# A change to a kernel

A Trainium2 kernel in Tile for eight cores. Each change is traced through the code before it is run; then its result is given, and at the end why.

## The inputs

From the reference program:

~~~python
kernel_name = 'mk_seq_preln_d1_jaxref_r8_c281ae'
~~~

The reference program's inputs, by name, type and shape, before any split over the cores:

~~~text
L0_attn_hidden_states: bfloat16 [16, 512, 128]
L0_attn_Wq: bfloat16 [128, 128]
L0_attn_bq: bfloat16 [128]
L0_attn_Wk: bfloat16 [128, 128]
L0_attn_bk: bfloat16 [128]
L0_attn_Wv: bfloat16 [128, 128]
L0_attn_bv: bfloat16 [128]
L0_attn_Wo: bfloat16 [128, 128]
L0_attn_bo: bfloat16 [128]
L0_attn_rel_bias: bfloat16 [32, 16]
L0_ffn_W1: bfloat16 [8, 128, 512]
L0_ffn_b1: bfloat16 [8, 512]
L0_ffn_W2: bfloat16 [8, 512, 128]
L0_ffn_b2: bfloat16 [8, 128]
L0_ffn_Wg: bfloat16 [128, 8]
L0_ffn_bg: bfloat16 [8]
~~~

## The kernel

This version passes the check below.

~~~python
import ml_dtypes
import numpy as np
from concourse import mybir
F32 = mybir.dt.float32
BF16 = mybir.dt.bfloat16
I32 = mybir.dt.int32
U32 = mybir.dt.uint32
ALU = mybir.AluOpType
ACT = mybir.ActivationFunctionType
P = 128
NB = 2
S = 512
D = 128
H = 16
HD = 8
E = 8
F = 512
KT = 4
G = 4
NBUCK = 32
BW = 188
WLEN = 320
BUCKET_START = [0, 1, 2, 3, 4, 5, 6, 7, 8, 9, 10, 11, 12, 13, 14, 15, 16, 18, 20, 21, 23, 25, 27, 30,
                32, 35, 39, 42, 46, 50, 54, 59]
KROWS = 15
BAND_LO, BAND_HI = 1e-11, 1e11
REC_LO, REC_HI = 1e-30, 1e17
CW = P + 8 + WLEN + 2 * KT * E
SCALE = float(1.0 / np.sqrt(HD))
EPS = 1e-5
W = "L0_attn_"
X = "L0_ffn_"
def input_shard_spec():
    return {"L0_attn_hidden_states": (("core_a", "core_b", "hbm"), None, None)}
def constants():
    ident = np.eye(P, dtype=np.float32)
    row = np.arange(P) % 32
    pos = np.arange(S)
    mk = np.zeros((P, S), np.float32)
    mq = np.zeros((P, S), np.float32)
    mk[row < 8] = 1.0
    mq[row < 8] = 1.0
    for m in range(3):
        for base in (8, 11):
            mk[row == base + m] = (pos // P == m + 1).astype(np.float32)
            mq[row == base + m] = (pos < P * (m + 1)).astype(np.float32)
    mk[row == 14] = 1.0
    cols = np.zeros((P, 8), np.float32)
    cols[:, 0] = (row >= 8) & (row < 11)
    cols[:, 1] = (row >= 11) & (row < 14)
    cols[:, 2] = row == 14
    cols[:, 3] = (row >= 8) & (row < 14)
    onehot = np.zeros((P, WLEN), np.float32)
    for xx in range(WLEN):
        rp = max(xx - 127, 0)
        bk = max(i for i in range(NBUCK) if BUCKET_START[i] <= rp)
        onehot[bk, xx] += 1.0
        onehot[NBUCK - 1, xx] -= 1.0
    iota = np.tile(np.arange(E, dtype=np.float32), (P, KT))
    half = np.tile(np.where(np.arange(E) % 2 == 0, 1.0, 0.5), (P, KT))
    return np.concatenate([ident, cols, onehot, iota, half, mk, mq], axis=1).astype(ml_dtypes.bfloat16)
def kernel(tc, ins, outs):
    nc = tc.nc
    out = outs[0]
    x_in = ins[W + "hidden_states"]
    v, sc, pe, gp = nc.vector, nc.scalar, nc.tensor, nc.gpsimd
    cnp = constants()
    ctab = nc.inline_tensor(cnp, name="consts")
    from contextlib import ExitStack
    with ExitStack() as st:
        cp = st.enter_context(tc.sbuf_pool(name="cp", bufs=1))
        wk = st.enter_context(tc.sbuf_pool(name="wk", bufs=2))
        big = st.enter_context(tc.psum_pool(name="big", bufs=3))
        small = st.enter_context(tc.psum_pool(name="small", bufs=2))
        dr = st.enter_context(tc.tile_pool(name="dr", bufs=1, space=nc_dram()))
        cs = cp.tile([P, CW], BF16, name="cs")
        masks = cp.tile([P, 2 * S], BF16, name="masks")
        x_sb = [cp.tile([P, KT, D], BF16, name=f"x{b}") for b in range(NB)]
        x_pm = [cp.tile([P, KT, D], BF16, name=f"xp{b}") for b in range(NB)]
        rb = cp.tile([NBUCK, H], BF16, name="rb")
        wqk = cp.tile([P, 2, D], BF16, name="wqk")
        bqk8 = cp.tile([8, 32], BF16, name="bqk8")
        wv = cp.tile([P, D], BF16, name="wv")
        wo = cp.tile([P, D], BF16, name="wo")
        rows = cp.tile([P, 2, D], BF16, name="rows")
        w10 = cp.tile([P, E, F], BF16, name="w10")
        wg0 = cp.tile([P, E], BF16, name="wg0")
        w1 = cp.tile([P, E, F], BF16, name="w1")
        w2 = cp.tile([P, E, KT, D], BF16, name="w2")
        wg = cp.tile([P, E], BF16, name="wg")
        b2 = cp.tile([E, D], BF16, name="b2")
        def load_x(b, hf, eng):
            eng.dma_start(out=x_sb[b][:, 2 * hf:2 * hf + 2, :],
                          in_=x_in[b].rearrange("(t p) d -> p t d", p=P)[:, 2 * hf:2 * hf + 2, :])
        load_x(0, 0, nc.sync)
        load_x(0, 1, nc.scalar)
        nc.sync.dma_start(out=cs[:], in_=ctab[:, 0:CW])
        nc.scalar.dma_start(out=rb[:], in_=ins[W + "rel_bias"][:, :])
        nc.scalar.dma_start(out=wqk[:, 0, :], in_=ins[W + "Wq"][:, :])
        nc.scalar.dma_start(out=wqk[:, 1, :], in_=ins[W + "Wk"][:, :])
        nc.sync.dma_start(out=bqk8[0:4, :], in_=ins[W + "bq"][:].rearrange("(g i) -> g i", g=G))
        nc.sync.dma_start(out=bqk8[4:8, :], in_=ins[W + "bk"][:].rearrange("(g i) -> g i", g=G))
        nc.sync.dma_start(out=masks[:], in_=ctab[:, CW:CW + 2 * S])
        ident = cs[:, 0:P]
        ccols = cs[:, P:P + 8]
        onehot = cs[0:NBUCK, P + 8:P + 8 + WLEN]
        o = P + 8 + WLEN
        iota = cs[:, o:o + KT * E].rearrange("p (t e) -> p t e", e=E)
        halfm = cs[:, o + KT * E:o + 2 * KT * E].rearrange("p (t e) -> p t e", e=E)
        mk = masks[:, 0:S]
        mq = masks[:, S:2 * S]
        sc.preload_act_table_set("exp_and_others")
        wpad = cp.tile([P, 2, G, P], BF16, name="wpad")
        gp.memset(wpad[:], 0.0)
        mhalf = cp.tile([P, KT], F32, name="mhalf")
        gp.memset(mhalf[:], -0.5)
        bpad = cp.tile([8, 4, 32], BF16, name="bpad")
        gp.memset(bpad[:], 0.0)
        va = [cp.tile([P, KT, H, 32], BF16, name=f"va{b}") for b in range(NB)]
        def vpad(b):
            gp.memset(va[b][:, :, :, HD:32], 0.0)
            gp.memset(va[b][:, :, :, HD:HD + 1], 1.0)
        rbx = cp.tile([NBUCK, G, 4, 32], BF16, name="rbx")
        gp.tensor_copy(out=rbx[:], in_=rb[:].rearrange("b (g i) -> b g i", g=G).unsqueeze(3).to_broadcast([NBUCK, G, 4, 32]))
        def pads():
            for t in range(2):
                gp.tensor_copy(out=wpad[:, t].rearrange("p g (i r) -> p g i r", r=32)[:, :, :, 0:HD],
                               in_=wqk[:, t].rearrange("p (g i j) -> p g i j", g=G, i=4))
            gp.tensor_copy(out=bpad[:, :, 0:HD], in_=bqk8[:].rearrange("a (i j) -> a i j", j=HD))
        eb = cp.tile([P, H, BW], BF16, name="eb")
        cvec = cp.tile([P, 2, G], F32, name="cvec")
        def relbias():
            wps = small.tile([H, WLEN], F32, name="sm")
            pe.matmul(wps[:], lhsT=rb[:], rhs=onehot, start=True, stop=True)
            wexp = cp.tile([H, WLEN], BF16, name="wexp")
            sc.activation(wexp[:], wps[:], ACT.Exp, scale=8.0)
            relb["wexp"] = wexp
            wdr = dr.tile([H, WLEN], BF16, name="wdr")
            nc.scalar.dma_start(out=wdr[:], in_=wexp[:])
            for q in range(4):
                (nc.sync if q % 2 else nc.scalar).dma_start(out=eb[:, 4 * q:4 * q + 4, :], in_=toep_ap(wdr, BW)[:, 4 * q:4 * q + 4, :])
        bad = cp.tile([P, 3], F32, name="bad")
        flag = [cp.tile([1, 1], I32, name=f"flag{b}") for b in range(NB)]
        ones = cp.tile([P, 1], F32, name="ones")
        def good(src, lo, hi, dst, shape):
            a = wk.tile(shape, F32, name="good")
            v.tensor_scalar(out=a[:], in0=src, scalar1=lo, scalar2=None, op0=ALU.is_ge)
            v.scalar_tensor_tensor(out=a[:], in0=src, scalar=hi, in1=a[:], op0=ALU.is_le, op1=ALU.mult)
            v.reduce_sum(out=dst, in_=a[:], axis=mybir.AxisListType.X)
            v.tensor_scalar(out=dst, in0=dst, scalar1=-1.0, scalar2=float(shape[1]), op0=ALU.mult, op1=ALU.add)
        def check_band():
            v.memset(bad[:], 0.0)
            v.memset(ones[:], 1.0)
            good(relb["wexp"][:], BAND_LO, BAND_HI, bad[0:H, 1:2], [H, WLEN])
        def check_sums(b):
            good(recs[:, b].rearrange("p t h -> p (t h)"), REC_LO, REC_HI, bad[:, 2 * b:2 * b + 1], [P, KT * H])
        def check_flag(b):
            ps = small.tile([1, 2], F32, name="sm")
            pe.matmul(ps[:], lhsT=ones[:], rhs=bad[:, b:b + 2], start=True, stop=True)
            tot = wk.tile([1, 1], F32, name="tot")
            v.reduce_sum(out=tot[:], in_=ps[:], axis=mybir.AxisListType.X)
            v.tensor_scalar(out=flag[b][:], in0=tot[:], scalar1=0.5, scalar2=None, op0=ALU.is_ge)
        relb = {}
        def columns():
            rps = small.tile([P, G, NBUCK], F32, name="sm")
            for g in range(G):
                pe.matmul(rps[:, g, :], lhsT=rbx[:, g].rearrange("b i r -> b (i r)"), rhs=ident[0:NBUCK, 0:NBUCK], start=True, stop=True)
            bps = small.tile([P, 2, G], F32, name="sm")
            pe.matmul(bps[:].rearrange("p t g -> p (t g)"), lhsT=bpad[:].rearrange("a i r -> a (i r)"), rhs=ident[0:8, 0:8], start=True, stop=True)
            ccf = cp.tile([P, 8], F32, name="ccf")
            v.tensor_copy(out=ccf[:], in_=ccols)
            cc = cp.tile([P, G], F32, name="cc")
            r31 = cp.tile([P, G], F32, name="r31")
            chi = cp.tile([P, G], BF16, name="chi")
            cl = cp.tile([P, G], F32, name="cl")
            v.tensor_scalar(out=r31[:], in0=rps[:, :, NBUCK - 1], scalar1=8.0 / SCALE, scalar2=None, op0=ALU.mult)
            v.tensor_scalar(out=cvec[:, 0, :], in0=bps[:, 0, :], scalar1=ccf[:, 3:4], scalar2=None, op0=ALU.add)
            v.scalar_tensor_tensor(out=cc[:], in0=rps[:, :, 0], scalar=8.0 / SCALE, in1=r31[:], op0=ALU.mult, op1=ALU.subtract)
            v.tensor_scalar(out=cvec[:, 1, :], in0=bps[:, 1, :], scalar1=ccf[:, 2:3], scalar2=None, op0=ALU.add)
            v.tensor_copy(out=chi[:], in_=cc[:])
            v.tensor_tensor(out=cl[:], in0=cc[:], in1=chi[:], op=ALU.subtract)
            v.scalar_tensor_tensor(out=cvec[:, 1, :], in0=chi[:], scalar=ccf[:, 0:1], in1=cvec[:, 1, :], op0=ALU.mult, op1=ALU.add)
            v.scalar_tensor_tensor(out=cvec[:, 1, :], in0=cl[:], scalar=ccf[:, 1:2], in1=cvec[:, 1, :], op0=ALU.mult, op1=ALU.add)
        def loads2():
            nc.sync.dma_start(out=wv[:], in_=ins[W + "Wv"][:, :])
            nc.sync.dma_start(out=rows[:, 0, :], in_=bc(ins[W + "bv"]))
            load_x(1, 0, nc.sync)
            load_x(1, 1, nc.sync)
        def loads3():
            nc.sync.dma_start(out=wo[:], in_=ins[W + "Wo"][:, :])
            nc.sync.dma_start(out=rows[:, 1, :], in_=bc(ins[W + "bo"]))
            nc.sync.dma_start(out=x_pm[0][:], in_=x_in[0].rearrange("(p t) d -> p t d", t=KT))
            nc.sync.dma_start(out=wg[:], in_=ins[X + "Wg"][:, :])
            nc.sync.dma_start(out=wg0[:], in_=ins[X + "Wg"][0:1, :].to_broadcast([P, E]))
            nc.sync.dma_start(out=b2[:], in_=ins[X + "b2"][:, :])
        def loadw1(q):
            es = slice(2 * q, 2 * q + 2)
            nc.sync.dma_start(out=w1[:, es, :], in_=ins[X + "W1"][es].rearrange("e d f -> d e f"))
            nc.sync.dma_start(out=w10[:, es, :], in_=ins[X + "W1"][es].rearrange("e d f -> d e f")[0:1].to_broadcast([P, 2, F]))
        def loadw2(e):
            nc.sync.dma_start(out=w2[:, e], in_=ins[X + "W2"][e].rearrange("(t p) d -> p t d", p=P))
        def loadxp1():
            nc.sync.dma_start(out=x_pm[1][:], in_=x_in[1].rearrange("(p t) d -> p t d", t=KT))
        def rstd_of(var, n, nm):
            y = wk.tile([P, n], F32, name="y" + nm)
            gp.tensor_scalar(out=y[:], in0=var, scalar1=EPS, scalar2=None, op0=ALU.add)
            gp.tensor_tensor(out=y[:], in0=y[:], in1=mhalf[:, 0:n], op=ALU.pow)
            return y
        def stats(src, nm):
            st6 = wk.tile([P, KT, 6], F32, name="st" + nm)
            mv = wk.tile([P, KT, 2], F32, name="mv" + nm)
            for t in range(KT):
                v.bn_stats(out=st6[:, t, :], in_=src[:, t, :])
            for t in range(KT):
                v.bn_aggr(out=mv[:, t, :], in_=st6[:, t, :])
            return mv, rstd_of(mv[:, :, 1], KT, nm)
        def transpose4(src, dst, add):
            tp = small.tile([P, KT, P], BF16, name="sm")
            for t in range(KT):
                pe.transpose(tp[:, t, :], src[:, t, :], ident)
            flat = tp[:].rearrange("p t q -> p (t q)")
            if add:
                v.tensor_scalar(out=dst, in0=flat, scalar1=add, scalar2=None, op0=ALU.add)
            else:
                v.tensor_copy(out=dst, in_=flat)
        xT = [cp.tile([P, S], BF16, name=f"xT{b}") for b in range(NB)]
        qa = [[cp.tile([P, S], BF16, name=f"qa{b}{g}") for g in range(G)] for b in range(NB)]
        ka = [[cp.tile([P, S], BF16, name=f"ka{b}{g}") for g in range(G)] for b in range(NB)]
        lnt = {}
        def ln1a(b):
            lnt[b] = stats(x_sb[b], "a")
        def ln1b(b):
            mv, y = lnt[b]
            xh = wk.tile([P, KT, D], BF16, name="xh")
            for t in range(KT):
                v.tensor_scalar(out=xh[:, t, :], in0=x_sb[b][:, t, :], scalar1=mv[:, t, 0:1], scalar2=y[:, t:t + 1],
                                op0=ALU.subtract, op1=ALU.mult)
            lnt[b] = xh
        def ln1c(b):
            transpose4(lnt[b], xT[b][:], None)
        def qk(b, g, t):
            ps = small.tile([P, S], F32, name="sm")
            pe.matmul(ps[:], lhsT=wpad[:, t, g, :], rhs=xT[b][:] if t == 0 else rev(xT[b], 0, KT), start=True, stop=True)
            dst, m = ((qa, mq), (ka, mk))[t]
            v.scalar_tensor_tensor(out=dst[b][g][:], in0=m, scalar=cvec[:, t, g:g + 1], in1=ps[:], op0=ALU.mult, op1=ALU.add)
        kz = [[cp.tile([P, S], BF16, name=f"kz{s}{o}") for o in range(2)] for s in range(2)]
        def kzero():
            for s in range(2):
                for o in range(2):
                    gp.memset(kz[1 - s][o][:], 0.0)
        def kspread(b, g):
            for i in range(4):
                nc.sync.dma_start(out=kz[g % 2][i % 2][32 * i:32 * i + 32, :], in_=ka[b][g][32 * i:32 * i + 32, :])
        xrev = [cp.tile([P, S], BF16, name=f"xr{b}") for b in range(NB)]
        def vrev(b):
            v.tensor_copy(out=xrev[b][:].rearrange("p (t k) -> p t k", k=P), in_=rev(xT[b], 0, KT))
        def vproj(b):
            ps = small.tile([P, KT, D], F32, name="sm")
            for t in range(KT):
                pe.matmul(ps[:, t, :], lhsT=xrev[b][:, t * P:(t + 1) * P], rhs=wv[:], start=True, stop=True)
            for t in range(KT):
                v.tensor_tensor(out=va[b][:, t, :, 0:HD], in0=ps[:, t, :].rearrange("p (h j) -> p h j", j=HD),
                                in1=rows[:, 0, :].rearrange("p (h j) -> p h j", j=HD), op=ALU.add)
        ctx = [cp.tile([P, KT, D], BF16, name=f"ctx{b}") for b in range(NB)]
        recs = cp.tile([P, NB, KT, H], F32, name="recs")
        ptiles = {}
        spsum = {}
        def score_mm(b, g, kt, pr):
            if kt == 0 and pr == 0:
                ptiles[b, g] = wk.tile([P, KT, 4, S], BF16, name="pt", bufs=3)
            ps = big.tile([P, 2, S], F32, name="bg")
            spsum[b, g, kt, pr] = ps
            for j in range(2):
                i = 2 * j + pr
                if b == 0 and g < 2:
                    pe.matmul(ps[:, j, :], lhsT=ka[b][g][32 * i:32 * i + KROWS, kt * P:(kt + 1) * P],
                              rhs=qa[b][g][32 * i:32 * i + KROWS, :], start=True, stop=True)
                else:
                    pe.matmul(ps[:, j, :], lhsT=kz[g % 2][pr][64 * j:64 * j + 64, kt * P:(kt + 1) * P],
                              rhs=qa[b][g][64 * j:64 * j + 64, :], start=True, stop=True)
        def score_exp(b, g, kt, pr):
            pt = ptiles[b, g]
            sc.activation(pt[:, kt, pr::2, :], spsum.pop((b, g, kt, pr))[:], ACT.Exp, scale=SCALE)
            if pr == 1:
                w = min(BW, S - kt * P)
                band = pt[:, kt, :, kt * P:kt * P + w]
                (v if (b, g) == (1, 3) and kt % 2 or b == 0 and kt == 3 else gp).tensor_tensor(out=band, in0=band, in1=eb[:, 4 * g:4 * g + 4, 0:w], op=ALU.mult)
        cus = {}
        def pva(b, g, hf):
            pt = ptiles[b, g]
            ps = small.tile([P, 2 * P], F32, name="sm")
            for kt in range(KT):
                for i in range(4):
                    pe.matmul(ps[32 * i:32 * i + 32, :], lhsT=va[b][:, kt, 4 * g + i, :], rhs=pt[:, kt, i, 2 * P * hf:2 * P * (hf + 1)],
                              start=(kt == 0), stop=(kt == KT - 1))
            cus[b, g, hf] = cu = wk.tile([P, 2 * P], BF16, name="cu")
            v.tensor_copy(out=cu[:], in_=ps[:])
        def pvb(b, g, hf):
            cu = cus.pop((b, g, hf))
            tp = small.tile([P, 2, 4, 32], BF16, name="sm")
            for t in range(2):
                pe.transpose(tp[:, t].rearrange("p i j -> p (i j)"), cu[:, t * P:(t + 1) * P], ident)
            rec = recs[:, b, 2 * hf:2 * hf + 2, 4 * g:4 * g + 4].unsqueeze(3)
            v.reciprocal(out=rec, in_=tp[:, :, :, HD:HD + 1])
            v.tensor_tensor(out=ctx[b][:, 2 * hf:2 * hf + 2, 32 * g:32 * g + 32].rearrange("p t (i j) -> p t i j", j=HD),
                            in0=tp[:, :, :, 0:HD], in1=rec.to_broadcast([P, 2, 4, HD]), op=ALU.mult)
        xb = [cp.tile([P, KT, D], F32, name=f"xb{b}") for b in range(NB)]
        xT2 = [cp.tile([P, S], BF16, name=f"xTT{b}") for b in range(NB)]
        comb = [cp.tile([P, KT, E], F32, name=f"comb{b}") for b in range(NB)]
        combh = [cp.tile([P, KT, E], F32, name=f"combh{b}") for b in range(NB)]
        acc = [cp.tile([P, KT, D], F32, name=f"acc{b}") for b in range(NB)]
        ob = [cp.tile([P, KT, D], BF16, name=f"ob{b}") for b in range(NB)]
        xh2 = [cp.tile([P, KT, D], BF16, name=f"xh2{b}") for b in range(NB)]
        def zero_rows():
            for b in range(NB):
                gp.memset(xh2[b][:, :, 0:1], 1.0)
        def xb_add(b):
            gp.tensor_tensor(out=xb[b][:], in0=x_pm[b][:], in1=rows[:, 1:2, :].to_broadcast([P, KT, D]), op=ALU.add)
        def w1fix(e):
            v.tensor_tensor(out=w1[:, e, :], in0=w1[:, e, :], in1=w10[:, e, :], op=ALU.subtract)
        def gatefix():
            v.tensor_tensor(out=wg[:], in0=wg[:], in1=wg0[:], op=ALU.subtract)
            nc.sync.dma_start(out=wg[0:1, :], in_=ins[X + "bg"][:].unsqueeze(0))
        def biasrow():
            nc.sync.dma_start(out=w1[0:1, :, :], in_=ins[X + "b1"][:, :].unsqueeze(0))
        def chain(b):
            T = {n: cp.tile(sh, dt, name=f"{n}{b}") for n, sh, dt in (
                ("cT", [P, S], BF16), ("lg", [P, KT, E], F32), ("mx", [P, KT, 8], F32), ("ix", [P, KT, 8], U32),
                ("df", [P, KT], F32), ("cbb", [P, KT, E], BF16), ("cbT", [E, KT, P], BF16))}
            def c0():
                transpose4(ctx[b], T["cT"][:], None)
            def c1():
                ps = small.tile([P, KT, D], F32, name="sm")
                for t in range(KT):
                    pe.matmul(ps[:, t, :], lhsT=T["cT"][:].rearrange("p (q t) -> p t q", t=KT)[:, t, :], rhs=wo[:], start=True, stop=True)
                v.tensor_tensor(out=acc[b][:], in0=ps[:], in1=xb[b][:], op=ALU.add)
            def c2():
                T["mv"], T["y"] = stats(acc[b], "b")
            def c4():
                for t in range(KT):
                    v.tensor_scalar(out=xh2[b][:, t, 1:D], in0=acc[b][:, t, 1:D], scalar1=T["mv"][:, t, 0:1], scalar2=T["y"][:, t:t + 1],
                                    op0=ALU.subtract, op1=ALU.mult)
            def c5():
                transpose4(xh2[b], xT2[b][:], None)
            def c6():
                ps = small.tile([P, KT, E], F32, name="sm")
                for t in range(KT):
                    pe.matmul(ps[:, t, :], lhsT=xT2[b][:, t * P:(t + 1) * P], rhs=wg[:], start=True, stop=True)
                lg = T["lg"]
                v.tensor_copy(out=lg[:], in_=ps[:])
                mx = T["mx"]
                ix = T["ix"]
                for t in range(KT):
                    v.max(out=mx[:, t, :], in_=lg[:, t, :])
                df = T["df"]
                v.tensor_tensor(out=df[:], in0=mx[:, :, 0], in1=mx[:, :, 1], op=ALU.subtract)
                for t in range(KT):
                    v.max_index(out=ix[:, t, :], in_max=mx[:, t, :], in_values=lg[:, t, :])
            def c7():
                th = wk.tile([P, KT], F32, name="th")
                sc.activation(th[:], T["df"][:], ACT.Tanh, scale=0.5)
                ixf = wk.tile([P, KT, 2], F32, name="ixf")
                v.tensor_copy(out=ixf[:], in_=T["ix"][:, :, 0:2])
                ww = wk.tile([P, KT, 2], F32, name="ww")
                v.tensor_scalar(out=ww[:, :, 0], in0=th[:], scalar1=0.5, scalar2=0.5, op0=ALU.mult, op1=ALU.add)
                v.tensor_scalar(out=ww[:, :, 1], in0=th[:], scalar1=-0.5, scalar2=0.5, op0=ALU.mult, op1=ALU.add)
                tmp = wk.tile([P, KT, E], F32, name="tmp")
                dsts = (comb[b], tmp)
                for k in range(2):
                    v.tensor_tensor(out=dsts[k][:], in0=iota, in1=ixf[:, :, k:k + 1].to_broadcast([P, KT, E]), op=ALU.is_equal)
                for k in range(2):
                    v.tensor_tensor(out=dsts[k][:], in0=dsts[k][:], in1=ww[:, :, k:k + 1].to_broadcast([P, KT, E]), op=ALU.mult)
                v.tensor_tensor(out=comb[b][:], in0=comb[b][:], in1=tmp[:], op=ALU.add)
                cbb = T["cbb"]
                v.tensor_copy(out=cbb[:], in_=comb[b][:])
                if b == 0:
                    v.tensor_tensor(out=combh[b][:], in0=comb[b][:], in1=halfm, op=ALU.mult)
            def c8():
                tp = small.tile([E, KT, P], BF16, name="sm")
                for t in range(KT):
                    pe.transpose(tp[:, t, :], T["cbb"][:, t, :], ident)
                cbT = T["cbT"]
                v.tensor_copy(out=cbT[:], in_=tp[:])
            def c9():
                ps2 = small.tile([P, KT, D], F32, name="sm")
                for t in range(KT):
                    pe.matmul(ps2[:, t, :], lhsT=T["cbT"][:, t, :], rhs=b2[:], start=True, stop=True)
                v.tensor_tensor(out=acc[b][:], in0=acc[b][:], in1=ps2[:], op=ALU.add)
            return [c0, c1, c2, c4, c5, c6, c7, c8, c9]
        atile = {}
        hps = {}
        def ffn_mm(b, t0, nt, e, c):
            n = min(KT, 8 // nt)
            if c == 0:
                atile[b, t0, e] = wk.tile([P, KT, nt * P], BF16, name="at", bufs=6)
            ps = big.tile([P, n, nt * P], F32, name="bg")
            hps[b, t0, e, c] = ps
            ffn_fill(ps, b, t0, nt, e, c)
        def ffn_fill(ps, b, t0, nt, e, c):
            n = min(KT, 8 // nt)
            for j in range(n):
                f = n * c + j
                pe.matmul(ps[:, j, :], lhsT=w1[:, e, f * P:(f + 1) * P], rhs=xT2[b][:, t0 * P:(t0 + nt) * P], start=True, stop=True)
        def ffn_act(b, t0, nt, e, c):
            n = min(KT, 8 // nt)
            a = atile[b, t0, e]
            ps = hps.pop((b, t0, e, c))
            dst = a[:, n * c:n * c + n, :]
            if e % 2 == 0 or b == 1:
                sc.activation(dst, ps[:], ACT.Silu if e % 2 else ACT.Gelu)
            else:
                th = wk.tile([P, n, nt * P], BF16, name="tanh")
                sc.activation(th[:], ps[:], ACT.Tanh, scale=0.5)
                v.scalar_tensor_tensor(out=dst, in0=th[:], scalar=1.0, in1=ps[:], op0=ALU.add, op1=ALU.mult)
        outps = {}
        def ffn_oa(b, t0, nt, e):
            a = atile.pop((b, t0, e))
            outps[b, t0, e] = ps = small.tile([P, nt, D], F32, name="sm")
            for t in range(nt):
                for f in range(KT):
                    pe.matmul(ps[:, t, :], lhsT=a[:, f, t * P:(t + 1) * P], rhs=w2[:, e, f, :], start=(f == 0), stop=(f == KT - 1))
        def ffn_ob(b, t0, nt, e, last):
            ps = outps.pop((b, t0, e))
            for t in range(nt):
                v.scalar_tensor_tensor(out=(ob if last else acc)[b][:, t0 + t, :], in0=ps[:, t, :], scalar=(comb if b else combh)[b][:, t0 + t, e:e + 1],
                                       in1=acc[b][:, t0 + t, :], op0=ALU.mult, op1=ALU.add)
        def ffn_out(b, t0, nt, e, last):
            ffn_oa(b, t0, nt, e)
            ffn_ob(b, t0, nt, e, last)
        exact = {}
        def exact_attention(b):
            wps = small.tile([H, WLEN], F32, name="sm")
            pe.matmul(wps[:], lhsT=rb[:], rhs=onehot, start=True, stop=True)
            wlog = wk.tile([H, WLEN], F32, name="good")
            v.tensor_scalar(out=wlog[:], in0=wps[:], scalar1=8.0, scalar2=None, op0=ALU.mult)
            if not exact:
                for n, sh, dt in (("wdl", [H, WLEN], F32), ("qd", [H, 32, S], BF16), ("kd", [H, 32, S], BF16),
                                  ("vd", [H, P, KT, 32], BF16), ("ld", [H, P, BW], F32), ("cd", [H, P, KT, HD], BF16)):
                    exact[n] = dr.tile(sh, dt, name=n)
                for n in ("mxr", "rec", "euler"):
                    exact[n] = cp.tile([P, 1], F32, name="x" + n)
            wdl, qd, kd, vd, ld, cd, mxr, rec, euler = exact.values()
            v.memset(euler[:], float(np.e))
            nc.sync.dma_start(out=wdl[:], in_=wlog[:])
            room = w10[:].rearrange("p e f -> p (e f)")
            lb4 = room[:, 0:8 * BW].bitcast(F32).rearrange("p (i w) -> p i w", i=4)
            for g in range(G):
                nc.sync.dma_start(out=lb4, in_=toep_ap(wdl, BW)[:, 4 * g:4 * g + 4, :])
                n = 4 * g
                nc.sync.dma_start(out=ld[n:n + 4].rearrange("i p w -> p i w"), in_=lb4)
                nc.sync.dma_start(out=qd[n:n + 4].rearrange("i r s -> (i r) s"), in_=qa[b][g][:])
                nc.sync.dma_start(out=kd[n:n + 4].rearrange("i r s -> (i r) s"), in_=ka[b][g][:])
            for t in range(KT):
                nc.sync.dma_start(out=vd[:, :, t, :].rearrange("h p c -> p h c"), in_=va[b][:, t])
            lb = room[:, 0:2 * BW].bitcast(F32)
            sb = room[:, 512:1536].bitcast(F32)
            pb = room[:, 1536:2048]
            pT = room[:, 2048:2560].rearrange("p (t q) -> p t q", t=KT)
            qh = room[0:32, 2560:3072]
            kh = room[0:32, 3072:3584]
            vh = room[:, 3584:3712].rearrange("p (t c) -> p t c", t=KT)
            co = room[:, 3712:3744].rearrange("p (t j) -> p t j", t=KT)
            with tc.For_i(0, H, 1) as n:
                one = bass_ds(n, 1)
                nc.sync.dma_start(out=qh, in_=qd[one].rearrange("o r s -> (o r) s"))
                nc.sync.dma_start(out=kh, in_=kd[one].rearrange("o r s -> (o r) s"))
                nc.sync.dma_start(out=vh, in_=vd[one].rearrange("o p t c -> (o p) t c"))
                nc.sync.dma_start(out=lb, in_=ld[one].rearrange("o p w -> (o p) w"))
                for qt in range(KT):
                    ps = small.tile([P, S], F32, name="sm")
                    pe.matmul(ps[:], lhsT=qh[0:KROWS, qt * P:(qt + 1) * P], rhs=kh[0:KROWS, :], start=True, stop=True)
                    v.tensor_scalar(out=sb, in0=ps[:], scalar1=SCALE, scalar2=None, op0=ALU.mult)
                    dg = sb[:, qt * P:(qt + 1) * P]
                    v.tensor_tensor(out=dg, in0=dg, in1=lb[:, 0:P], op=ALU.add)
                    if qt:
                        lw = sb[:, (qt - 1) * P:(qt - 1) * P + BW - P]
                        v.tensor_tensor(out=lw, in0=lw, in1=lb[:, P:BW], op=ALU.add)
                    v.reduce_max(out=mxr[:], in_=sb, axis=mybir.AxisListType.X)
                    v.tensor_scalar(out=sb, in0=sb, scalar1=mxr[:], scalar2=None, op0=ALU.subtract)
                    v.tensor_tensor(out=pb, in0=euler[:].to_broadcast([P, S]), in1=sb, op=ALU.pow)
                    tp = small.tile([P, KT, P], BF16, name="sm")
                    for t in range(KT):
                        pe.transpose(tp[:, t, :], pb[:, t * P:(t + 1) * P], ident)
                    v.tensor_copy(out=pT, in_=tp[:])
                    po = small.tile([P, 32], F32, name="sm")
                    for t in range(KT):
                        pe.matmul(po[:], lhsT=pT[:, t, :], rhs=vh[:, t, :], start=(t == 0), stop=(t == KT - 1))
                    v.reciprocal(out=rec[:], in_=po[:, HD:HD + 1])
                    v.tensor_scalar(out=co[:, qt, :], in0=po[:, 0:HD], scalar1=rec[:], scalar2=None, op0=ALU.mult)
                nc.sync.dma_start(out=cd[one].rearrange("o p t j -> (o p) t j"), in_=co)
            for t in range(KT):
                nc.sync.dma_start(out=ctx[b][:, t, :].rearrange("p (h j) -> p h j", j=HD),
                                  in_=cd[:, :, t, :].rearrange("h p j -> p h j"))
        every = {}
        def send(b, t0, nt, last):
            ev = cp.tile([P, 8, nt, D], BF16, name=f"every{b}{t0}")
            with tc.collective(replica_groups=[list(range(8))], shared_outs=[ev[:]], sems=1) as ccx:
                (recv,) = ccx.sems
                inc = ccx.remote_dma_broadcast_einops(ev[:].rearrange("p r t d -> p r (t d)"),
                                                      ob[b][:, t0:t0 + nt, :].rearrange("p t d -> p (t d)"),
                                                      remote_sem=recv, repeat="R p f -> S p R f")
                ccx.wait_inc(recv, inc, acquire=[ev[:]])
            dst = out[:, :, :].rearrange("(r b) (p t) d -> b p r t d", b=NB, t=KT)
            for q in range(2):
                (nc.scalar if last and q == 0 else nc.sync).dma_start(out=dst[b][:, 4 * q:4 * q + 4, t0:t0 + nt, :], in_=ev[:, 4 * q:4 * q + 4])
        ET = mybir.EngineType
        with tc.manual_schedule(engines={ET.PE, ET.Activation, ET.DVE, ET.Pool, ET.SP}):
            loads2()
            relbias()
            ln1a(0)
            pads()
            ln1b(0)
            ln1c(0)
            columns()
            qk(0, 0, 0)
            qk(0, 0, 1)
            kzero()
            ln1a(1)
            vpad(0)
            vpad(1)
            q = []
            extras = {}
            def at(k, *fns):
                extras.setdefault(k, []).extend(fns)
            def unit(b, g):
                return 32 * b + 8 * g
            for b in range(NB):
                for g in range(G):
                    for kt in range(KT):
                        for pr in range(2):
                            q.append((lambda b=b, g=g, kt=kt, pr=pr: score_mm(b, g, kt, pr),
                                      lambda b=b, g=g, kt=kt, pr=pr: score_exp(b, g, kt, pr)))
            for b in range(NB):
                for g in range(G):
                    u = unit(b, g)
                    if (b, g) != (1, 3):
                        nb, ng = (b, g + 1) if g < 3 else (b + 1, 0)
                        uq, uk = (u, u + 1) if nb == 0 else ((13, 14), (20, 21), (40, 43), (46, 48))[ng]
                        at(uq, lambda nb=nb, ng=ng: qk(nb, ng, 1))
                        if u:
                            at(max(u, uq), lambda nb=nb, ng=ng: kspread(nb, ng))
                        at(uk, lambda nb=nb, ng=ng: qk(nb, ng, 0))
                        for k, f in enumerate((pva, pvb)):
                            for hf in range(2):
                                at(u + 10 + 2 * hf + 2 * k, lambda b=b, g=g, hf=hf, f=f: f(b, g, hf))
            at(1, loads3)
            at(1, lambda: vrev(0))
            at(2, lambda: ln1b(1))
            at(3, lambda: vproj(0), zero_rows)
            at(5, lambda: ln1c(1))
            for n in range(4):
                at((10, 13, 18, 21)[n], lambda n=n: loadw1(n))
            for n, e in enumerate((1, 3, 5, 7, 0, 2, 4, 6)):
                at(26 + 2 * n, lambda e=e: loadw2(e))
                at(27 + n, lambda e=e: w1fix(e))
            at(12, check_band)
            at(16, lambda: xb_add(0))
            at(18, lambda: vrev(1))
            at(22, lambda: vproj(1), gatefix)
            at(25, loadxp1)
            at(35, biasrow)
            at(38, lambda: xb_add(1))
            ch0 = chain(0)
            def guard(b, redo):
                rv = nc.values_load(flag[b][:], min_val=0, max_val=1)
                with tc.If(rv > 0):
                    exact_attention(b)
                    for f in redo:
                        f()
            for n, f in zip((7, 9, 11, 14, 16, 17, 19, 21, 23), ch0):
                at(32 + n, f)
            at(32 + 7, lambda: check_sums(0))
            at(32 + 8, lambda: check_flag(0))
            at(32 + 10, lambda: guard(0, ch0[:2]))
            def ffn0(e, c):
                return (lambda: ffn_mm(0, 0, KT, e, c), lambda: ffn_act(0, 0, KT, e, c))
            woven = {32 + k: ((1, 3, 5, 7)[n // 2], n % 2) for n, k in enumerate((18, 19, 21, 22, 24, 25, 27, 28))}
            for n, e in enumerate((1, 3, 5)):
                at(32 + (22, 25, 29)[n], lambda e=e: ffn_out(0, 0, KT, e, False))
            at(63, lambda: pva(1, 3, 0), lambda: pva(1, 3, 1))
            full = []
            for n, it in enumerate(q):
                full.append((n, it))
                if n in woven:
                    full.append((None, ffn0(*woven[n])))
            tail_extra = {}
            def tat(k, *fns):
                tail_extra.setdefault(k, []).extend(fns)
            tail = [ffn0(e, c)[:2] for e in (0, 2, 4, 6) for c in range(2)]
            for e in (0, 2, 4, 6):
                for c in range(2):
                    tail.append((lambda e=e, c=c: ffn_mm(1, 0, KT, e, c), lambda e=e, c=c: ffn_act(1, 0, KT, e, c)))
            ch = ch1 = chain(1)
            tat(0, lambda: pvb(1, 3, 0), lambda: pvb(1, 3, 1), lambda: check_sums(1))
            tat(1, ch[0], lambda: check_flag(1))
            tat(2, ch[1], lambda: guard(1, ch1[:2]), ch[2], lambda: ffn_out(0, 0, KT, 7, False))
            tat(3, ch[3], lambda: ffn_oa(0, 0, KT, 0))
            tat(5, ch[4], lambda: ffn_ob(0, 0, KT, 0, False))
            tat(6, lambda: ffn_out(0, 0, KT, 2, False))
            tat(7, ch[5], lambda: ffn_out(0, 0, KT, 4, False))
            tat(8, lambda: ffn_out(0, 0, KT, 6, True), lambda: send(0, 0, KT, False))
            tat(11, ch[6])
            tat(12, ch[7])
            tat(13, ch[8])
            for n, e in enumerate((0, 2, 4, 6)):
                tat((14, 15, 16, 17)[n], lambda e=e: ffn_out(1, 0, KT, e, False))
            for t0, nt in ((0, 2), (2, 1), (3, 1)):
                for e in (1, 3, 5, 7):
                    post = [lambda e=e, t0=t0, nt=nt: ffn_out(1, t0, nt, e, e == 7)]
                    if e == 7:
                        post.append(lambda t0=t0, nt=nt: send(1, t0, nt, t0 == 3))
                    tail.append((lambda e=e, t0=t0, nt=nt: ffn_mm(1, t0, nt, e, 0), lambda e=e, t0=t0, nt=nt: ffn_act(1, t0, nt, e, 0), post))
            full += [(("t", n), it) for n, it in enumerate(tail)]
            LA = 2
            pend = []
            for k in range(len(full) + LA + 1):
                if k < len(full):
                    full[k][1][0]()
                if k >= LA and k - LA < len(full):
                    key, it = full[k - LA]
                    it[1]()
                    if isinstance(key, int):
                        for f in extras.get(key, ()):
                            f()
                    elif key is not None:
                        for f in tail_extra.get(key[1], ()):
                            f()
                    for f in pend:
                        f()
                    pend = it[2] if len(it) > 2 else []
            for f in pend:
                f()
def bass_ds(i, n):
    import concourse.bass as bass
    return bass.ds(i, n)
def nc_dram():
    import concourse.bass as bass
    return bass.MemoryType.DRAM
def rev(t, first, n):
    import concourse.bass as bass
    base = t[:, first * P + P - 1:first * P + P]
    ap = [list(base.ap[0])] + ([[P, n]] if n > 1 else []) + [[-1, P]]
    return bass.AP(tensor=base.tensor, offset=base.offset, ap=ap)
def bc(vec):
    return vec[:].unsqueeze(0).to_broadcast([P, vec.shape[0]])
def toep_ap(t, n):
    import concourse.bass as bass
    base = t[:, 0:n]
    return bass.AP(tensor=base.tensor, offset=base.offset, ap=[[1, P], [WLEN, H], [1, n]])
~~~

## The check

Each version is built for the chip and then run in the instruction-level simulator with its race detector on. The run must end, and the outputs must be finite and agree with the reference within bounds. A version can fail by a data race, a semaphore race, a deadlock, NaN or inf, wrong values, a read of memory that it has not written, or a refusal by the build. The simulator fills memory that was never written with NaN and refuses most reads of bytes that still belong to an earlier tile. Tile gives a tile its slot at its first write; tiles of one tag take their slots in the order in which the code first writes them, while other ready work may be reordered; a deadlock over slots is found when the kernel is built. The race detector takes semaphore waits and drains, with what follows from them, as order. Queue order serves between TensorE's matmuls and transposes, except in the row-tile case below; on another engine it does not order a compute instruction's write after an earlier compute instruction's read, whatever the distance. It also counts as data races, when nothing orders them, two engines on one PSUM bank and 32-partition quadrant, reads included; two matmuls from different row tiles of one tiling mode into one bank and quadrant; and two Pool instructions in which different Q7 cores both read or both write the same 16 partitions, the cores being counted from each operand's start partition. A wait on an engine's compute instruction covers its earlier compute instructions. Most reads of SBUF or PSUM bytes last written under another tensor's name are refused, padding included.

## Change 1, to the kernel above

~~~diff
--- before.py
+++ after.py
@@ -139,27 +139,30 @@
             nc.scalar.dma_start(out=wdr[:], in_=wexp[:])
             for q in range(4):
                 (nc.sync if q % 2 else nc.scalar).dma_start(out=eb[:, 4 * q:4 * q + 4, :], in_=toep_ap(wdr, BW)[:, 4 * q:4 * q + 4, :])
-        bad = cp.tile([P, 3], F32, name="bad")
+        ok = [cp.tile([P, KT * H + 1], F32, name=f"ok{b}") for b in range(NB)]
         flag = [cp.tile([1, 1], I32, name=f"flag{b}") for b in range(NB)]
         ones = cp.tile([P, 1], F32, name="ones")
-        def good(src, lo, hi, dst, shape):
-            a = wk.tile(shape, F32, name="good")
-            v.tensor_scalar(out=a[:], in0=src, scalar1=lo, scalar2=None, op0=ALU.is_ge)
-            v.scalar_tensor_tensor(out=a[:], in0=src, scalar=hi, in1=a[:], op0=ALU.is_le, op1=ALU.mult)
-            v.reduce_sum(out=dst, in_=a[:], axis=mybir.AxisListType.X)
-            v.tensor_scalar(out=dst, in0=dst, scalar1=-1.0, scalar2=float(shape[1]), op0=ALU.mult, op1=ALU.add)
+        def good(src, lo, hi, dst):
+            v.tensor_scalar(out=dst, in0=src, scalar1=lo, scalar2=None, op0=ALU.is_ge)
+            v.scalar_tensor_tensor(out=dst, in0=src, scalar=hi, in1=dst, op0=ALU.is_le, op1=ALU.mult)
         def check_band():
-            v.memset(bad[:], 0.0)
             v.memset(ones[:], 1.0)
-            good(relb["wexp"][:], BAND_LO, BAND_HI, bad[0:H, 1:2], [H, WLEN])
+            a = wk.tile([H, WLEN], F32, name="good")
+            good(relb["wexp"][:], BAND_LO, BAND_HI, a[:])
+            for b in range(NB):
+                v.memset(ok[b][:, KT * H:], 1.0)
+                v.tensor_reduce(out=ok[b][0:H, KT * H:], in_=a[:], op=ALU.min, axis=mybir.AxisListType.X)
         def check_sums(b):
-            good(recs[:, b].rearrange("p t h -> p (t h)"), REC_LO, REC_HI, bad[:, 2 * b:2 * b + 1], [P, KT * H])
+            good(recs[:, b].rearrange("p t h -> p (t h)"), REC_LO, REC_HI, ok[b][:, 0:KT * H])
         def check_flag(b):
-            ps = small.tile([1, 2], F32, name="sm")
-            pe.matmul(ps[:], lhsT=ones[:], rhs=bad[:, b:b + 2], start=True, stop=True)
+            ps = small.tile([1, KT * H + 1], F32, name="sm")
+            pe.matmul(ps[:], lhsT=ones[:], rhs=ok[b][:], start=True, stop=True)
             tot = wk.tile([1, 1], F32, name="tot")
             v.reduce_sum(out=tot[:], in_=ps[:], axis=mybir.AxisListType.X)
-            v.tensor_scalar(out=flag[b][:], in0=tot[:], scalar1=0.5, scalar2=None, op0=ALU.is_ge)
+            v.tensor_scalar(out=flag[b][:], in0=tot[:], scalar1=float(P * (KT * H + 1)) - 0.5, scalar2=None, op0=ALU.is_lt)
+        flagreg = {}
+        def load_flag(b):
+            flagreg[b] = nc.values_load(flag[b][:], min_val=0, max_val=1)
         relb = {}
         def columns():
             rps = small.tile([P, G, NBUCK], F32, name="sm")
@@ -562,16 +565,16 @@
             at(38, lambda: xb_add(1))
             ch0 = chain(0)
             def guard(b, redo):
-                rv = nc.values_load(flag[b][:], min_val=0, max_val=1)
-                with tc.If(rv > 0):
+                with tc.If(flagreg[b] > 0):
                     exact_attention(b)
                     for f in redo:
                         f()
-            for n, f in zip((7, 9, 11, 14, 16, 17, 19, 21, 23), ch0):
+            for n, f in zip((7, 8, 9, 13, 16, 17, 19, 21, 23), ch0):
                 at(32 + n, f)
-            at(32 + 7, lambda: check_sums(0))
-            at(32 + 8, lambda: check_flag(0))
-            at(32 + 10, lambda: guard(0, ch0[:2]))
+            at(32 + 6, lambda: check_sums(0))
+            at(32 + 7, lambda: check_flag(0))
+            at(32 + 8, lambda: load_flag(0))
+            extras[32 + 9].insert(0, lambda: guard(0, ch0[:2]))
             def ffn0(e, c):
                 return (lambda: ffn_mm(0, 0, KT, e, c), lambda: ffn_act(0, 0, KT, e, c))
             woven = {32 + k: ((1, 3, 5, 7)[n // 2], n % 2) for n, k in enumerate((18, 19, 21, 22, 24, 25, 27, 28))}
@@ -593,8 +596,8 @@
             ch = ch1 = chain(1)
             tat(0, lambda: pvb(1, 3, 0), lambda: pvb(1, 3, 1), lambda: check_sums(1))
             tat(1, ch[0], lambda: check_flag(1))
-            tat(2, ch[1], lambda: guard(1, ch1[:2]), ch[2], lambda: ffn_out(0, 0, KT, 7, False))
-            tat(3, ch[3], lambda: ffn_oa(0, 0, KT, 0))
+            tat(2, ch[1], ch[2], lambda: load_flag(1), lambda: ffn_out(0, 0, KT, 7, False))
+            tat(3, lambda: guard(1, ch1[:3]), ch[3], lambda: ffn_oa(0, 0, KT, 0))
             tat(5, ch[4], lambda: ffn_ob(0, 0, KT, 0, False))
             tat(6, lambda: ffn_out(0, 0, KT, 2, False))
             tat(7, ch[5], lambda: ffn_out(0, 0, KT, 4, False))
~~~

### Trace

1. The diff, hunk by hunk.
 - Hunk 1: `bad` [P,3] becomes `ok[0]`, `ok[1]`, each [128, 65] F32. `good` writes its 0/1 result into `dst` without summing.
 - `check_band` writes column 64 of both `ok` tiles, the first 16 rows through `tensor_reduce(op=ALU.min)`. Tag "good" in `wk` is now [16, 320] only.
 - `check_flag`: the "sm" PSUM tile goes from [1,2] to [1,65]; the threshold becomes 8319.5 with `is_lt`.
 - `load_flag` is new and puts a value in `flagreg[b]`.
 - Hunk 2: `guard` reads `flagreg[b]`. Batch 0: c0 at 39, c1 at 40, c2 at 41, c4 at 45, check_sums at 38, check_flag at 39, load_flag at 40, guard first in `extras[41]`.
 - Hunk 3: batch 1: c1, c2 and `load_flag(1)` at tail 2; `guard(1, ch1[:3])` opens tail 3, ahead of `ch[3]`.

2. Is the flag arithmetic right? With all values in range, `ok[b]` holds 1.0 in 128 × 65 = 8320 places. The matmul with `ones` gives 65 column sums of at most 128, and `reduce_sum` gives 8320, all exact in fp32. 8320 < 8319.5 is false, so the flag is 0. One bad element gives 8319, so the flag is 1. The sense matches the old one.

3. Is every byte of `ok[b]` written before the matmul reads it? Column 64 gets `v.memset(ok[b][:, KT * H:], 1.0)` on all 128 rows at key 12, then the reduce covers rows 0 to 15. Columns 0 to 63 come from `good(..., ok[b][:, 0:KT * H])`. Nothing is left out. `ones` is set in `check_band` before either use.

4. Are the operands legal? `tensor_reduce` runs along the free axis, [16,320] to [16,1], F32 on VectorE. `scalar_tensor_tensor` has out and in1 on identical bytes in SBUF, element for element. The PSUM tile takes 65 × 4 = 260 bytes of one 2 KiB bank. The matmul has K=128, M=1, N=65. SBUF growth is about 0.5 KiB, which needs no sum.

5. Does `check_sums(0)` at key 38 come after the last write of `recs[:, 0]`? Unit (0,3) starts at 24, so pva falls at 34 and 36, and pvb at 36 and 38. The unit loop appended `pvb(0,3,1)` to `extras[38]` before `check_sums(0)` was appended, so the writer is ahead in the code, and Tile tracks the dependency on `recs`. At 39, c0 reads `ctx[0]` after the same pvb.

6. Is batch 0's redo consistent? At 41 the list begins with the guard through `insert(0, ...)`, and c2 stands later in it. The redo is `ch0[:2]`, c0 and c1. c0 writes `T["cT"]`, a tile taken once from `cp`. c1 writes `acc[0]`, also from `cp`. Their only other tiles are "sm" tiles used up within the function. c2 then computes statistics from whichever `acc[0]` exists. Both branches leave valid data.

7. Can the earlier load hang or lose its register? `load_flag(0)` at 40 follows `check_flag(0)` at 39 in code order; its producers are ahead of it on PE and VectorE. Between load and guard comes only one `score_mm`/`score_exp` pair, which does not write that register in the printed lines. Each batch has its own entry of `flagreg`. How `values_load` keeps its value is not printed, and the Trainium skill does not say.

8. Are "sm" slots held across an If? `ffn_oa` holds one from tail 3 to tail 5, but in tail 3 the guard stands before `ffn_oa`. At 41 no "sm" tile is waiting for a later reader. No slot cycle appears.

9. Batch 1's redo is now `ch1[:3]`: c0, c1, c2. c2 is `T["mv"], T["y"] = stats(acc[b], "b")`. What does calling it a second time do? `stats` calls `wk.tile` anew for "stb" and "mvb", and `rstd_of` calls it for "yb". So the Python dictionary entry is rebound while tracing, whether or not the branch is taken on the chip.
 The calls in order for tag "mvb", with `bufs=2`:
 - c2 of batch 0 at key 41: tile A, read by c4 of batch 0 at key 45.
 - `ch[2]` at tail 2: tile B, `T["mv"]` = B.
 - `guard(1, ch1[:3])` at tail 3, inside `tc.If(flagreg[b] > 0)`: tile C, `T["mv"]` = C.
 Tag "yb" runs the same way.

10. Which tile does the next reader name? `ch[3]` is c4, called right after the guard and outside the If: `scalar1=T["mv"][:, t, 0:1], scalar2=T["y"][:, t:t + 1]`. `T` now holds C and its companion y. Their only writers, `v.bn_aggr(out=mv[...])` and the two `gp` instructions on `y`, are inside the If.

11. Is the branch taken in the check? The flag is 1 only if an exp of the bias leaves 1e-11..1e11 or a reciprocal of a row sum leaves 1e-30..1e17. Layer-normed activations with ordinary drawn weights stay far inside, and the path is a fallback. The drawn values are not printed, yet the 0 case is the expected one.

12. With flag 0, C is never written in the run. With two slots, A, B and C map to slots 0, 1 and 0 once A is released after its c4. The bytes c4 reads for C were last written as tile A, batch 0's mean and variance; for "yb" likewise batch 0's rstd. That is a read of bytes that still belong to an earlier tile, which the simulator refuses. B, holding the right statistics, has no reader left.

13. Does any line close this? No line saves `T["mv"]` and `T["y"]` before the guard or restores them after it, and no line outside the If copies C. In the old order, `ch[2]` followed `guard(1, ch1[:2])`, so the names were bound last outside the branch. Batch 0 still has that form.

14. Remaining places: `ch[4]` reads `xh2`, a `cp` tile, so only c4 meets the bad names. The `acc[1]` rewrite in the redo is ordered with the c2 reads by Tile's tracking. The "good" tag in `exact_attention` keeps shape [16,320].

15. Weighing: the rebinding in step 9 is fixed at trace time and does not depend on the schedule; it bites whenever flag 1 is 0. The first meeting point is c4 of batch 1 in tail 3, reading `T["mv"]` and `T["y"]` that only the skipped branch writes. Were such a read let through, batch 1 would be normalised with batch 0's statistics, which would give wrong values. Under the stated check, the refusal of the read is the expected first failure.

Verdict before the run: it reads memory that it has not written, or goes out of bounds (chance of passing: 4 in 100).

### Result

The version read memory that it had not written, or went out of bounds.

~~~text
concourse.bass_interp.WorkerFailure: Worker process crashed during simulation: 1 (exit code 1), 2 (exit code 1), 3 (exit code 1), 4 (exit code 1), 5 (exit code 1), 6 (exit code 1), 7 (exit code 1), 8 (exit code 1)
Worker 1 raised RuntimeError: Attempt to read data for sbuf tensor mvb_1723 (id: 163) accessed memory that's potentially conflicting with
- mvb_1008 (line 214, id: 126)
(The other workers' errors are in this exception's `raised`, and on stderr.)
~~~

## Trying a fix

Steps 9, 10 and 12 found this fault. In the message, `mvb_1723` (id 163) is tile C, bound in the skipped redo and read by c4 of batch 1; `mvb_1008` (line 214, id 126) is tile A, batch 0's statistics, whose slot C took.

~~~diff
--- before.py
+++ after.py
@@ -205,17 +205,20 @@
         def loadxp1():
             nc.sync.dma_start(out=x_pm[1][:], in_=x_in[1].rearrange("(p t) d -> p t d", t=KT))
-        def rstd_of(var, n, nm):
-            y = wk.tile([P, n], F32, name="y" + nm)
+        def rstd_of(var, y, n):
             gp.tensor_scalar(out=y[:], in0=var, scalar1=EPS, scalar2=None, op0=ALU.add)
             gp.tensor_tensor(out=y[:], in0=y[:], in1=mhalf[:, 0:n], op=ALU.pow)
             return y
-        def stats(src, nm):
+        def stats(src, nm, old=None):
             st6 = wk.tile([P, KT, 6], F32, name="st" + nm)
-            mv = wk.tile([P, KT, 2], F32, name="mv" + nm)
+            if old is None:
+                mv = wk.tile([P, KT, 2], F32, name="mv" + nm)
+                y = wk.tile([P, KT], F32, name="y" + nm)
+            else:
+                mv, y = old
             for t in range(KT):
                 v.bn_stats(out=st6[:, t, :], in_=src[:, t, :])
             for t in range(KT):
                 v.bn_aggr(out=mv[:, t, :], in_=st6[:, t, :])
-            return mv, rstd_of(mv[:, :, 1], KT, nm)
+            return mv, rstd_of(mv[:, :, 1], y, KT)
         def transpose4(src, dst, add):
             tp = small.tile([P, KT, P], BF16, name="sm")
@@ -339,5 +342,6 @@
                 v.tensor_tensor(out=acc[b][:], in0=ps[:], in1=xb[b][:], op=ALU.add)
             def c2():
-                T["mv"], T["y"] = stats(acc[b], "b")
+                old = (T["mv"], T["y"]) if "mv" in T else None
+                T["mv"], T["y"] = stats(acc[b], "b", old)
             def c4():
                 for t in range(KT):
~~~

The redo of c2 now writes the tiles that `ch[2]` filled before the guard, so c4 finds valid mean and rstd with the branch taken or skipped. Order and early load stay. No tile is added; tags "mvb" and "yb" lose one each. "stb" is still taken anew in the branch but is used up there. The remaining risk is a later fault in tail 3 or beyond that the crash hid; it seems small. Chance of passing: 88 in 100.

The patched version was refused by the build.

~~~text
(TensorTensor: I-913)Source Kernel "test_kernel:timed_kernel"File "kernel.py",line 487 [INTERNAL_ERROR] [NCC_IBIR766] Instruction I-913 (TensorTensor) cannot run on engine DVE: TensorTensor 'pow' is only supported on the Pool engine; it has no datapath on engine [DVE] and produces an out-of-bounds NEFF. This is an instruction-specific engine requirement. Please check if the opcode is allowed to run on this engine with this exact instruction configuration. - Please open a support ticket at https:/issues/new. You may also be able to obtain more information using the 'XLA_IR_DEBUG' and 'XLA_HLO_DEBUG' environment variables.
~~~

### A second try, on top of the first

The run was refused at the build, so it neither confirms nor refutes the first cause; that patch introduced no `pow` on VectorE. The message names `TensorTensor 'pow'` on DVE, instruction I-913, at `kernel.py` line 487. Counting back from `at(38, lambda: xb_add(1))` (562 before the change, 565 after), the `pow` of `exact_attention` stood at 480, then 483; the first patch adds four lines, giving 487. That line is `v.tensor_tensor(out=pb, ...)`, unchanged since the passing kernel; why it was accepted there is not shown. The build wants this operation on Pool. The other `pow`, in `rstd_of`, is already on `gp`. Here `pb`, `sb` and `euler` all lie in SBUF, so Pool can reach them, and moving the one instruction keeps the fallback's arithmetic.

~~~diff
--- before.py
+++ after.py
@@ -485,5 +485,5 @@
                     v.reduce_max(out=mxr[:], in_=sb, axis=mybir.AxisListType.X)
                     v.tensor_scalar(out=sb, in0=sb, scalar1=mxr[:], scalar2=None, op0=ALU.subtract)
-                    v.tensor_tensor(out=pb, in0=euler[:].to_broadcast([P, S]), in1=sb, op=ALU.pow)
+                    gp.tensor_tensor(out=pb, in0=euler[:].to_broadcast([P, S]), in1=sb, op=ALU.pow)
                     tp = small.tile([P, KT, P], BF16, name="sm")
                     for t in range(KT):
~~~

The only VectorE `pow` moves to Pool, where the message says it is supported; both copies of the fallback call the same function. Tile orders Pool against the VectorE subtraction before it and the TensorE transposes after it. No tile or byte is added, and all operands start at partition 0. Risks are the broadcast input with a BF16 output on Pool, and a fault that the refusal still hides, including in the first patch. Chance of passing: 80 in 100.

The patched version passed the check.

The pass confirms that c4 of batch 1 needed tiles also written when the arm is skipped, and that with both edits the build accepts the kernel; the version was not run on a chip. The reuse edit cures the first fault and keeps all of the change, giving up nothing. The first edit alone was refused by the build; the second was not run alone. The first message shows that batch 1's arm was skipped, and nothing printed shows a run that takes an arm, so the pass is no evidence for the values that the fallback or its `pow` on Pool would compute. The failing version reached the simulator with the `pow` on VectorE, so the runs do not show why only the later build refused it. No other `pow` needs mending.

## Why change 1 failed

The deciding rule: a tile first written in a conditional arm holds nothing of its own after a skipped arm, and the simulator refuses most reads of bytes that still belong to an earlier tile. The stated check and the first message give it. Before the change, `ch[2]` ran after the guard and filled fresh tiles on both paths.

A chip would be harmed too: by the code, c4 would normalise batch 1 with whatever the slots held, most likely batch 0's mean and rstd (not run).

The second rule comes from the build's message: a TensorTensor `pow` is supported on the Pool engine only. The fallback's `pow` is older than the change and has no part in the stale read; a skipped branch is still built.

The trace in hindsight. The forecast was right. Steps 9 to 12 decided it, and they hold.

Step 11 took flag 0 as the expected case without printed values; the message supports it, since a taken arm would have written the tile. Step 7 left open how `values_load` keeps its value; the patched version leaves `flagreg` alone and passed in the simulator. The trace named no second fault: its wrong-values remark is the same fault on a chip (not run), and step 4, on legal operands, looked at the changed lines and not at the fallback's `pow` on VectorE, which the build refused in the first try.

To carry over. When a function that allocates a tile and stores it in a shared Python name is re-traced inside a conditional arm, check which tile later code outside the arm names, and whether that tile is written when the arm is skipped.
